# A change to a kernel

A Trainium2 kernel in raw Bass. Each change is traced through the code before it is run; then its result is given, and at the end why.

## The inputs

From the reference program:

~~~python
kernel_name = 'mk_hybrid_d1_jaxref_r8_c2da5f'
~~~

The reference program's inputs, by name, type and shape:

~~~text
L0_attn_a_x: float32 [16, 512, 128]
L0_attn_a_ln0_w: float32 [128]
L0_attn_a_ln0_b: float32 [128]
L0_attn_a_ln1_w: float32 [4, 128]
L0_attn_a_ln1_b: float32 [4, 128]
L0_attn_a_ln2_w: float32 [4, 128]
L0_attn_a_ln2_b: float32 [4, 128]
L0_attn_a_time_decay: float32 [4, 128]
L0_attn_a_time_first: float32 [4, 128]
L0_attn_a_tmk: float32 [4, 128]
L0_attn_a_tmv: float32 [4, 128]
L0_attn_a_tmr: float32 [4, 128]
L0_attn_a_Wk: float32 [4, 128, 128]
L0_attn_a_Wv: float32 [4, 128, 128]
L0_attn_a_Wr: float32 [4, 128, 128]
L0_attn_a_Wo: float32 [4, 128, 128]
L0_attn_a_cmk: float32 [4, 128]
L0_attn_a_cmr: float32 [4, 128]
L0_attn_a_Wck: float32 [4, 512, 128]
L0_attn_a_Wcv: float32 [4, 128, 512]
L0_attn_a_Wcr: float32 [4, 128, 128]
L0_attn_b_w_qkv: float32 [192, 128]
L0_attn_b_w_out: float32 [128, 64]
L0_attn_b_b_out: float32 [128]
L0_ffn_w_gate: float32 [352, 128]
L0_ffn_w_up: float32 [352, 128]
L0_ffn_w_down: float32 [128, 352]
~~~

## The kernel

This version passes the check below. Parts that the changes do not touch are left out, as marked.

~~~python
from contextlib import ExitStack
import concourse.bass as bass
from concourse import mybir
F32 = mybir.dt.float32
U32 = mybir.dt.uint32
I32 = mybir.dt.int32
ALU = mybir.AluOpType
ACT = mybir.ActivationFunctionType
AX = mybir.AxisListType.X
L, NB, T, C, F, I, D = 4, 16, 512, 128, 512, 352, 64
NT = T // 128
NR = L * NB
# ... lines 13 to 18 left out
SEED = LN2 * (127.0 - 0.04367744889921346)
CUBIC, LEAD = 0.9991106956842978, 1.000889996847986
CAP = 30.0
WK, WV, WR, WO, WCK, WCR, WCV, NW = 0, 1, 2, 3, 4, 8, 9, 13
# ... lines 23 to 29 stand in the diff
ATT_AT, FFN2_AT = FFN_AT + 16, FFN_AT + 25
TICKS = FFN2_AT + 35
class Waits:
    def __init__(self, engine):
        self.engine, self.seen = engine, {}
    def wait_ge(self, semaphore, value):
        if value > self.seen.get(semaphore, 0):
            self.seen[semaphore] = value
            self.engine.wait_ge(semaphore, value)
# ... lines 39 to 46 left out
class Bank:
    def __init__(self, ap):
        self.ap, self.until = ap, (None, 0)
    def hand_over(self, semaphore, value):
        before, self.until = self.until, (semaphore, value)
        return before
def hybrid_program(nc, x_in, weights, vecs, rows, fp4w, qkv, wout, mask, ident, out):
    ctx = ExitStack()
    with ctx:
# ... lines 56 to 59 left out
        def sem(name):
            return ctx.enter_context(nc.semaphore("s_" + name))
        class Norm:
            def __init__(self, name, size, lag=0, beside=None):
                self.size, self.lag = size, lag
                self.stats, self.z = sem(name + "_stats"), sem(name + "_z")
                if beside:
                    self.nr, self.st2, self.rs2, at = beside.nr, beside.st2, beside.rs2, NT
                else:
                    self.nr, at = sem(name + "_nr"), 0
# ... lines 70 to 73 left out
        W = sb("W", [128, L, NW * 128])
        W2 = sb("W2", [128, L, 128])
        vec = sb("vec", [128, NV, L])
        ew = sb("ew", [128, L])
        wneg = sb("wneg", [128, L])
        omt = sb("omt", [128, 3, L])
        row = sb("row", [128, 3, 128])
        WG = sb("WG", [128, I])
        WU = sb("WU", [128, I])
        WD = sb("WD", [128, 3, 128])
        wqkv = sb("wqkv", [64, 3, 128])
        AW = sb("AW", [128, 2, 128])
        wo_s = sb("wo_s", [64, 128])
        msk = sb("msk", [128, 128])
        idn = sb("idn", [128, 128])
# ... lines 89 to 91 left out
        bT, bK, bV, bO, bF0, bF1, bR, bKV = bank
        pT, pK, pV, pO, pF0, pF1, pR, pKV = [k.ap for k in bank]
# ... lines 94 to 99 left out
        dh1, dh2 = ring("dh1", 2, [128, T]), ring("dh2", 2, [128, T])
        xt, xk, xc, cr = [ring(k, 2, [128, T]) for k in ("xt", "xk", "xc", "cr")]
        kf = ring("kf", 3, [128, 4, T])
# ... lines 103 to 109 stand in the diff
        pM = ps[:, 6:8, 0:I]
        lent_T, lent_O, lent_V, lent_X, lent_Y, lent_M = {}, {}, {}, {}, {}, {}
        az, ax, av = z2, xc, sr
        WE = big[:, 0, :].rearrange("p (k c) -> p k c", k=4)
        P, PT = [kf[1], big], [kf[2], kf[0]]
        bS, pS, bY, pY = [bF0, bF1, bR, bF0], [pF0, pF1, pR, pF0], [bT, bO, bT, bO], [pT, pO, pT, pO]
        xi = ring("xi", 2, [128, T])
        iz = xi
# ... lines 118 to 122 left out
        n_2 = Norm("ln2", 3, LN2_LAG, n_1)
        n_f, n_a = Norm("ff", 2), Norm("at", 2)
        x_here = [sem(f"x_here{b}") for b in range(4)] + [sem(f"x_here{4 * b}_on") for b in range(1, 4)]
# ... lines 126 to 134 stand in the diff
            "pp", "d", "args", "argr", "ed", "ek", "er")]
        rv_done, s1_done, bb_done, aa_done, den_done, seed_done, y_done, ps_done, sq1_done = [sem(k) for k in (
            "rv", "s1", "bb", "aa", "den", "seed", "y", "ps", "sq1")]
        u_done, num_done, p_done, rwkv_done = [sem(k) for k in ("u", "num", "gated", "rwkv")]
        wo_mm, xa_done, turned2, h2_done, dh2_done, xk_done, xc_done = [sem(k) for k in (
            "wo_mm", "xa", "turned2", "h2", "dh2", "xk", "xc")]
        kf_mm, relu_done = [[sem(f"{k}{f}") for f in range(4)] for k in ("kf_mm", "relu")]
        sq_done = [sem("kfsq0"), sem("kfsq1")]
        cr_mm, cr_done, kv_mm, gate_done, x_done = [sem(k) for k in ("cr_mm", "cr", "kv_mm", "gate", "x")]
        q_steps, q_y, q_xq, q_turned, wg_done, wu_done, wd_done = [sem(k) for k in (
            "q_steps", "q_y", "q_xq", "q_turned", "wg", "wu", "wd")]
        aw_mm, aw_done = sem("aw_mm"), sem("aw")
        f_res, fx_am, fx_s, fx_ri, fx_y, fx_m, fx_t, fx_q, fx_xq, f_turned, fx_done = [sem(k) for k in (
            "f_res", "fx_am", "fx_s", "fx_ri", "fx_y", "fx_m", "fx_t", "fx_q", "fx_xq", "f_turned", "fx")]
        g_mm, u_mm, silu_done, hu_done, fh_am, fh_s, fh_ri = [sem(k) for k in (
            "g_mm", "u_mm", "silu", "hu", "fh_am", "fh_s", "fh_ri")]
        fh_y, fh_m, fh_t, fh_q, fh_xq = [[sem(f"{k}{half}") for half in range(2)] for k in ("fh_y", "fh_m", "fh_t", "fh_q", "fh_xq")]
        h_turned, hq_done = [[sem(f"{k}{n}") for n in range(3)] for k in ("h_turned", "hq")]
        fx_x, down_mm, f_x = sem("fx_x"), sem("down_mm"), sem("f_x")
        a_bias, a_turned, ax_done, ag_mm, av_mm, ag_done, av_done = [sem(k) for k in (
            "a_bias", "a_turned", "ax", "ag_mm", "av_mm", "ag", "av")]
        sim_mm, msk_done, amax_done, ap_done, ari_done, p_turned, pt_done, pv_mm, a_x = [sem(k) for k in (
            "sim_mm", "msk", "amax", "ap", "ari", "p_turned", "pt", "pv_mm", "a_x")]
        chunk = lambda a, j: a[:, j * 128:(j + 1) * 128]
        by_tok = lambda a: a[:, :].rearrange("p (j c) -> p j c", j=NT)
        to_toks = lambda k: row[:, k:k + 1, :].to_broadcast([128, NT, 128])
        blocks = lambda a: a.rearrange("p (k b) -> p k b", b=16)
        spread = lambda s, n: s.unsqueeze(2).to_broadcast([128, n, 16])
        w_of = lambda r, k: W[:, r // NB, k * 128:(k + 1) * 128]
        w2_of = lambda r: W2[:, r // NB, :]
        v_of = lambda r, k: vec[:, k, r // NB:r // NB + 1]
        col = lambda a, r: a[:, r // NB:r // NB + 1]
        halves = lambda a, k: a[:, k * 2 * I:(k + 1) * 2 * I]
# ... lines 168 to 173 stand in the diff
            return t - ATT_AT if ATT_AT <= t < ATT_AT + NB else None
        def vector():
            e = nc.vector
            w = Waits(e)
            def stats(g, n, src):
                w.wait_ge(g.nr, n + g.lag - g.size + 1)
                for k in range(NT // 2):
                    last = e.bn_stats(g.of(g.st, n)[:, 2 * k:2 * k + 2, :].rearrange("p a s -> p (a s)"),
                                      src[:, k * 256:(k + 1) * 256].rearrange("p (a c) -> p c a", a=2))
# ... lines 183 to 198 stand in the diff
                w.wait_ge(w_mixed, W_OPS * l + 1)
                e.tensor_scalar(wk(WV), wk(WV), vec[:, TMV, l:l + 1], None, ALU.mult).then_inc(w_mixed, 1)
                if l == 0:
                    for k, (matrix, mix) in enumerate(((WK, TMK), (WR, TMR))):
                        e.tensor_scalar(WE[:, 2 * k, :], wk(matrix), vec[:, mix, 0:1], None, ALU.mult)
                        e.tensor_scalar(WE[:, 2 * k + 1, :], wk(matrix), omt[:, mix - TMK, 0:1], None, ALU.mult).then_inc(we_done, 1)
            def block_max(am, values):
                return e.tensor_reduce(am, values, AX, ALU.max, apply_absolute_value=True)
            def block_scale(s, am):
                return e.tensor_scalar(s, am, SIXTH_UP, LEAST_UP, ALU.mult, ALU.max)
            def weights_scales(u):
                if u == 0:
                    w.wait_ge(fp4_here, 16)
                    am, s = [wsc[:, k, :] for k in range(2)]
                    block_max(am, blocks(qw)).then_inc(q_steps, 1)
                    w.wait_ge(q_steps, 1)
                    block_scale(s, am).then_inc(q_steps, 1)
                    w.wait_ge(q_steps, 2)
                    e.reciprocal(am, s).then_inc(q_steps, 1)
# ... lines 218 to 225 stand in the diff
                    w.wait_ge(q_steps, 5)
                    e.tensor_tensor(qt, qw, qm, ALU.add).then_inc(q_steps, 1)
                    w.wait_ge(q_steps, 6)
                    e.tensor_tensor(qt, qt, qm, ALU.subtract).then_inc(q_steps, 1)
            def init_stats(b):
                if 0 <= b < NB:
                    w.wait_ge(x_here[b if b < 4 else 3 + b // 4], 16 if b < 4 else 64)
                    stats(n_in, b, X[b])
            def init_affine(b):
# ... lines 235 to 246 stand in the diff
                    w.wait_ge(k_done, r - 1)
                    w.wait_ge(dh1_done, r + 1 - EARLY)
                    e.scalar_tensor_tensor(out=xt[r % 2][:, :], in0=dh1[r % 2][:, :], scalar=v_of(r, TMK), in1=h1[r % 3][:, 0:T],
                                           op0=ALU.mult, op1=ALU.add).then_inc(xt_done, 1)
            def mix_rt(r):
                if EARLY <= r < NR:
                    w.wait_ge(r_mm, r - 2)
                    w.wait_ge(dh1_done, r + 1 - EARLY)
                    e.scalar_tensor_tensor(out=sr[r % 3][:, :], in0=dh1[r % 2][:, :], scalar=v_of(r, TMR), in1=h1[r % 3][:, 0:T],
# ... lines 256 to 262 stand in the diff
                    e.tensor_tensor_scan(pp[r % 2][:, 1:T + 1], col(wneg, r).to_broadcast([128, T]), pK[:, :], -1e38,
                                         ALU.add, ALU.max).then_inc(pp_done, 1)
            def sub_d(r):
# ... lines 266 to 270 left out
            def arg_r(r):
                if 0 <= r < NR:
                    w.wait_ge(rwkv_done, r - 1)
                    w.wait_ge(d_done, r + 1)
                    e.tensor_scalar(er[r % 2][:, :], dd[r % 2][:, :], v_of(r, TF), CAP, ALU.add, ALU.min).then_inc(argr_done, 1)
            def mul_rv(r):
                if 0 <= r < NR:
# ... lines 278 to 280 left out
                    e.tensor_tensor(rv[r % 2][:, :], er[r % 2][:, :], pV[:, :], ALU.mult).then_inc(rv_done, 1)
            def mul_s1(r):
                if 0 <= r < NR:
# ... lines 284 to 286 left out
                    e.tensor_tensor(s1[r % 2][:, :], ed[r % 2][:, 1, :], pV[:, :], ALU.mult).then_inc(s1_done, 1)
            def scan_bb(r):
                if 0 <= r < NR:
# ... lines 290 to 292 left out
                    e.tensor_tensor_scan(bb[r % 2][:, 1:T + 1], pT[:, :], ed[r % 2][:, 1, :], 0.0,
                                         ALU.mult, ALU.add).then_inc(bb_done, 1)
            def scan_aa(r):
                if 0 <= r < NR:
# ... lines 297 to 299 left out
                    e.tensor_tensor_scan(aa[r % 2][:, 1:T + 1], pT[:, :], s1[r % 2][:, :], 0.0,
                                         ALU.mult, ALU.add).then_inc(aa_done, 1)
            def mul_u(r):
                if 0 <= r < NR:
                    w.wait_ge(sq1_done, r + 1)
                    w.wait_ge(ps_done, r + 1)
                    e.scalar_tensor_tensor(out=pO[:, :], in0=pO[:, :], scalar=CUBIC, in1=p[r % 2][:, :],
                                           op0=ALU.add, op1=ALU.mult).then_inc(u_done, 1)
            def gated(r):
                if 0 <= r < NR:
# ... lines 310 to 312 left out
                    e.scalar_tensor_tensor(out=p[r % 2][:, :], in0=pV[:, :], scalar=1.0, in1=rv[r % 2][:, :],
                                           op0=ALU.add, op1=ALU.mult).then_inc(p_done, 1)
            def rwkv(r):
                if 0 <= r < NR:
                    w.wait_ge(u_done, r + 1)
                    e.scalar_tensor_tensor(out=rc[r % 2][:, :], in0=er[r % 2][:, :], scalar=2.0, in1=pO[:, :],
                                           op0=ALU.subtract, op1=ALU.mult).then_inc(rwkv_done, 1)
            def add_xa(r):
                if 0 <= r < NR:
                    w.wait_ge(wo_mm, r + 1)
                    e.tensor_tensor(X[r % NB][:, :], X[r % NB][:, :], pO[:, :], ALU.add).then_inc(xa_done, 1)
# ... lines 324 to 327 left out
            def mix_k(r):
                if 0 <= r < NR:
                    w.wait_ge(kf_mm[3], r - 1)
                    w.wait_ge(dh2_done, r + 1)
                    e.scalar_tensor_tensor(out=xk[r % 2][:, :], in0=dh2[r % 2][:, :], scalar=v_of(r, CMK), in1=h2[r % 2][:, 0:T],
                                           op0=ALU.mult, op1=ALU.add).then_inc(xk_done, 1)
            def mix_r(r):
                if 0 <= r < NR:
                    w.wait_ge(cr_mm, r - 1)
                    w.wait_ge(dh2_done, r + 1)
                    e.scalar_tensor_tensor(out=xc[r % 2][:, :], in0=dh2[r % 2][:, :], scalar=v_of(r, CMR), in1=h2[r % 2][:, 0:T],
                                           op0=ALU.mult, op1=ALU.add).then_inc(xc_done, 1)
            def gate(r):
                if 0 <= r < NR:
                    w.wait_ge(cr_done, r + 1)
                    w.wait_ge(kv_mm, r + 1)
                    e.scalar_tensor_tensor(out=cr[r % 2][:, :], in0=cr[r % 2][:, :], scalar=1.0, in1=pKV[:, :],
                                           op0=ALU.add, op1=ALU.mult).then_inc(gate_done, 1)
# ... lines 346 to 370 left out
                    w.wait_ge(fx_t, n + 1)
                    e.scalar_tensor_tensor(out=fz[n % 3][:, 0:T], in0=pX[:, :], scalar=FLOOR, in1=fz[n % 3][:, 0:T],
                                           op0=ALU.max, op1=ALU.subtract).then_inc(fx_q, 1)
# ... lines 374 to 380 stand in the diff
                    e.tensor_tensor(hh[n % 3][:, j * I:(j + 1) * I], th[i % 2][:, 0:I], pU[j % 2][:, 0:I],
                                    ALU.mult).then_inc(hu_done, 1)
            def fh_max(n):
# ... lines 384 to 411 left out
            def a_mask(n, i):
                if n in range(NB):
                    last = chunk(pS[i], i)
                    w.wait_ge(att_here, 48)
                    w.wait_ge(sim_mm, NT * n + i + 1)
                    e.tensor_tensor(last, last, msk[:, :], ALU.add).then_inc(msk_done, 1)
# ... lines 418 to 427 left out
            def a_add(n):
                if n in range(NB):
# ... lines 430 to 432 left out
                    for j in range(NT):
                        last = e.scalar_tensor_tensor(
                            out=chunk(X[n], j), in0=chunk(pKV, j), scalar=sm[n % 2][:, 0, j:j + 1], in1=chunk(X[n], j),
                            op0=ALU.mult, op1=ALU.add)
                    last.then_inc(a_x, 1)
            prepare_vectors()
            for t in range(TICKS):
# ... lines 440 to 470 left out
                fh_add(ffn_job(t - 6), 0)
                init_affine(t - 1)
                mul_up(ffn_job(t - 5), 2)
# ... lines 474 to 486 stand in the diff
                mul_rv(t - 5)
                mul_s1(t - 5)
                fh_inverse(ffn_job(t - 5))
                a_mask(att_job(t - 5), 0)
        def gpsimd():
            e = nc.gpsimd
            w, own = Waits(e), Steps(sem("gpsimd_steps"))
            def constants():
                e.memset(mhalf[:, :], -0.5).then_inc(consts, 1)
                for bufs, value in ((h1, 0.0), (h2, 0.0), (pp, -1e38), (aa, 0.0), (bb, 0.0)):
                    for k in bufs:
                        e.memset(k[:, 0:1], value).then_inc(consts, 1)
            def roots(rs, st, done, scale=1.0, eps=EPS):
                k = st.shape[1]
                w.wait_ge(consts, PADS)
                e.tensor_scalar(rs[:, 2, :], st[:, :, 2], scale / 128.0, eps, ALU.mult, ALU.add).then_inc(*own.next())
                e.tensor_scalar(rs[:, 1, :], st[:, :, 1], -1.0, None, ALU.mult)
# ... lines 504 to 506 left out
                e.tensor_tensor(rs[:, 1, :], rs[:, 1, :], rs[:, 0, :], ALU.mult).then_inc(done, 1)
            def rsqrt(g, n, scale=1.0, eps=EPS):
                w.wait_ge(g.z, n - g.size + 1)
                w.wait_ge(g.stats, n + 1)
                roots(g.of(g.rs, n), g.of(g.st, n), g.nr, scale, eps)
# ... lines 512 to 514 left out
            def weights_divided(u):
                if u == 0:
                    w.wait_ge(q_steps, 3)
                    e.tensor_tensor(blocks(qw), blocks(qw), spread(wsc[:, 0, :], NQ // 16), ALU.mult).then_inc(q_y, 1)
            def weights_scaled(u):
                if u == 0:
                    w.wait_ge(q_steps, 7)
                    e.tensor_tensor(blocks(qw), blocks(qt), spread(wsc[:, 1, :], NQ // 16), ALU.mult).then_inc(q_xq, 1)
# ... lines 523 to 536 left out
            def add_den(r):
                if 0 <= r < NR:
                    w.wait_ge(rv_done, r + 1)
                    w.wait_ge(bb_done, r + 1)
                    e.tensor_tensor(er[r % 2][:, :], er[r % 2][:, :], bb[r % 2][:, 0:T], ALU.add).then_inc(den_done, 1)
            def add_num(r):
                if 0 <= r < NR:
                    w.wait_ge(rv_done, r + 1)
                    w.wait_ge(aa_done, r + 1)
                    e.tensor_tensor(rv[r % 2][:, :], rv[r % 2][:, :], aa[r % 2][:, 0:T], ALU.add).then_inc(num_done, 1)
            def mul_y(r):
                if 0 <= r < NR:
                    w.wait_ge(seed_done, r + 1)
                    e.tensor_tensor(er[r % 2][:, :], er[r % 2][:, :], rc[r % 2][:, :], ALU.mult).then_inc(y_done, 1)
            def scaled_p(r):
                if 0 <= r < NR:
                    w.wait_ge(p_done, r + 1)
                    w.wait_ge(seed_done, r + 1)
                    e.tensor_tensor(p[r % 2][:, :], p[r % 2][:, :], rc[r % 2][:, :], ALU.mult).then_inc(ps_done, 1)
# ... lines 556 to 561 left out
            def add_xb(r):
                if 0 <= r < NR:
                    w.wait_ge(gate_done, r + 1)
                    e.tensor_tensor(X[r % NB][:, :], X[r % NB][:, :], cr[r % 2][:, :], ALU.add).then_inc(x_done, 1)
            def add_res(n):
                if n in range(NB):
                    w.wait_ge(x_done, NR - NB + n + 1)
                    w.wait_ge(xi_here[n % 2], 16 * (n // 2 + 1))
                    e.tensor_tensor(X[n][:, :], X[n][:, :], xi[n % 2][:, :], ALU.add).then_inc(f_res, 1)
# ... lines 571 to 573 left out
            def fx_divided(n):
                if n in range(2 * NB):
                    w.wait_ge(fx_ri, n + 1)
                    e.tensor_tensor(blocks(fz[n % 3][:, 0:T]), blocks(fz[n % 3][:, 0:T]), spread(xsc[n % 2][:, 0, :], 32),
                                    ALU.mult).then_inc(fx_y, 1)
            def fx_scaled(n):
                if n in range(2 * NB):
                    w.wait_ge(fx_q, n + 1)
                    e.tensor_tensor(blocks(fz[n % 3][:, 0:T]), blocks(fz[n % 3][:, 0:T]), spread(xsc[n % 2][:, 1, :], 32),
                                    ALU.mult).then_inc(fx_xq, 1)
            def fh_divided(n, k):
                if n in range(2 * NB):
                    w.wait_ge(fh_ri, n + 1)
                    h = blocks(halves(hh[n % 3], k))
                    e.tensor_tensor(h, h, spread(hsc[n % 2][:, 0, k * 44:(k + 1) * 44], 44), ALU.mult).then_inc(fh_y[k], 1)
            def fh_scaled(n, k):
                if n in range(2 * NB):
                    w.wait_ge(fh_q[k], n + 1)
                    h = blocks(halves(hh[n % 3], k))
                    e.tensor_tensor(h, h, spread(hsc[n % 2][:, 1, k * 44:(k + 1) * 44], 44), ALU.mult).then_inc(fh_xq[k], 1)
# ... lines 594 to 596 left out
            def add_bias(n):
                if n in range(NB):
                    w.wait_ge(n_a.z, n + 1)
                    e.tensor_tensor(by_tok(X[n]), by_tok(X[n]), to_toks(2), ALU.add).then_inc(a_bias, 1)
            constants()
            for t in range(TICKS):
# ... lines 603 to 609 stand in the diff
                add_bias(att_job(t - 8))
                add_num(t - 8)
                fx_scaled(ffn_job(t - 6))
# ... lines 613 to 616 left out
                add_xb(t - 14)
                sub_dh(t - 11)
                rsqrts(t - 4)
# ... lines 620 to 626 stand in the diff
            def normalise(g, n, src, dst):
                rs = g.of(g.rs, n)
                w.wait_ge(g.nr, n + g.lag + 1)
                for j in range(NT):
                    last = e.activation(chunk(dst, j), chunk(src, j), ACT.Identity, bias=rs[:, 1, j:j + 1],
                                        scale=rs[:, 0, j:j + 1])
                last.then_inc(g.z, 1)
# ... lines 634 to 658 stand in the diff
                    normalise(n_1, r, X[r % NB], z1[r % 2])
            def keep_h1(r):
                if 0 <= r < NR:
                    w.wait_ge(consts, PADS)
# ... lines 663 to 668 left out
                    e.activation(h1[r % 3][:, 1:T + 1], pT[:, :], ACT.Identity, bias=v_of(r, LN1B),
                                 scale=v_of(r, LN1W)).then_inc(h1_done, 1)
            def tanh_r(r):
                if 0 <= r < NR:
                    w.wait_ge(*lent_V[r])
                    w.wait_ge(r_mm, r + 1)
# ... lines 675 to 681 stand in the diff
                    e.activation(ed[r % 2][:, 0, :], dd[r % 2][:, :], ACT.Relu, bias=col(ew, r))
                    e.activation(ed[r % 2][:, 1, :], dd[r % 2][:, :], ACT.Relu, bias=col(wneg, r), scale=-1.0).then_inc(args_done, 1)
            def exp_d(r):
                if 0 <= r < NR:
                    w.wait_ge(*lent_T[r])
                    w.wait_ge(args_done, r + 1)
                    e.activation(pT[:, :], ed[r % 2][:, 0, :], ACT.Exp, scale=-1.0).then_inc(ed_done, 1)
            def exp_k(r):
                if 0 <= r < NR:
                    w.wait_ge(args_done, r + 1)
                    e.activation(ed[r % 2][:, 1, :], ed[r % 2][:, 1, :], ACT.Exp, scale=-1.0).then_inc(ek_done, 1)
# ... lines 693 to 696 left out
            def seeds(r):
                if 0 <= r < NR:
                    w.wait_ge(wo_mm, r - 1)
                    w.wait_ge(den_done, r + 1)
                    e.activation(rc[r % 2][:, :], er[r % 2][:, :].bitcast(I32), ACT.Exp, bias=SEED,
                                 scale=-LN2 / 2.0 ** 23).then_inc(seed_done, 1)
# ... lines 703 to 711 left out
            def keep_h2(r):
                if 0 <= r < NR:
# ... lines 714 to 716 left out
                    e.activation(h2[r % 2][:, 1:T + 1], pT[:, :], ACT.Identity, bias=v_of(r, LN2B),
                                 scale=v_of(r, LN2W)).then_inc(h2_done, 1)
            def relu(r, f):
                if 0 <= r < NR:
                    w.wait_ge(kv_mm, r - 2)
# ... lines 722 to 729 left out
            def tanh_c(r):
                if 0 <= r < NR:
                    w.wait_ge(x_done, r - 1)
                    w.wait_ge(cr_mm, r + 1)
                    e.activation(cr[r % 2][:, :], pR[:, :], ACT.Tanh, scale=0.5).then_inc(cr_done, 1)
# ... lines 735 to 742 left out
            def keep_fx(n):
                if n in range(2 * NB):
# ... lines 745 to 748 left out
                    e.activation(fx[n % 2][:, :], pT[:, :], ACT.Copy).then_inc(fx_done, 1)
            def silu(n, j):
                if n in range(2 * NB):
# ... lines 752 to 755 left out
                    e.activation(th[i % 2][:, 0:I], pG[j % 2][:, 0:I], ACT.Silu).then_inc(silu_done, 1)
            def fx_magic(n):
                if n in range(2 * NB):
                    w.wait_ge(*lent_X[n])
                    w.wait_ge(fx_y, n + 1)
                    e.activation(pX[:, :], fz[n % 3][:, 0:T], ACT.Abs, scale=STEP).then_inc(fx_m, 1)
            def fh_magic(n, k):
                if n in range(2 * NB):
# ... lines 764 to 766 left out
                    e.activation(pM, by_two(halves(hh[n % 3], k)), ACT.Abs, scale=STEP).then_inc(fh_m[k], 1)
            def keep_hq(n, i):
                if n in range(2 * NB):
                    o, k = KC[i]
                    w.wait_ge(kv_mm, NR)
# ... lines 772 to 775 left out
                    e.activation(hq[n % 2][i][0:k, :], (pT, pO, pV)[i][0:k, :], ACT.Copy).then_inc(hq_done[i], 1)
            def put_x(n):
                if n in range(2 * NB):
                    w.wait_ge(*lent_Y[n])
                    w.wait_ge(a_x if n >= NB else f_res, n % NB + 1)
                    e.activation(pX[:, :], X[n % NB][:, :], ACT.Copy).then_inc(fx_x, 1)
            def keep_x(n):
                if n in range(2 * NB):
                    w.wait_ge(down_mm, n + 1)
                    e.activation(X[n % NB][:, :], pX[:, :], ACT.Copy).then_inc(f_x, 1)
# ... lines 786 to 790 left out
            def keep_ax(n):
                if n in range(NB):
                    w.wait_ge(cr_mm, NR)
# ... lines 794 to 796 left out
                    e.activation(ax[n % 2][:, :], pT[:, :], ACT.Copy).then_inc(ax_done, 1)
            def keep_ag(n):
                if n in range(NB):
                    w.wait_ge(sim_mm, NT * n - NT)
                    w.wait_ge(ag_mm, n + 1)
                    e.activation(ag[n % 2][:, :], pK[:, :], ACT.Copy, scale=0.125).then_inc(ag_done, 1)
            def keep_av(n):
                if n in range(NB):
# ... lines 805 to 807 left out
                    e.activation(av[n % 3][:, :], pV[:, :], ACT.Copy).then_inc(av_done, 1)
            def a_exp(n, i):
                if n in range(NB):
                    size, s = (i + 1) * 128, sm[n % 2]
                    w.wait_ge(kv_mm, NR)
# ... lines 813 to 816 left out
            def keep_pt(n, j):
                if n in range(NB):
                    w.wait_ge(pv_mm, n - 1)
                    w.wait_ge(p_turned, NT * n + j + 1)
                    e.activation(PT[n % 2][:, j, j * 128:T], pY[j][:, j * 128:T], ACT.Copy).then_inc(pt_done, 1)
            prepare_vectors()
            for t in range(TICKS):
# ... lines 824 to 836 left out
                keep_x(ffn_job(t - 9))
                relu(t - 11, 3)
                keep_pt(att_job(t - 7), 0)
# ... lines 840 to 846 stand in the diff
                keep_pt(att_job(t - 7), 3)
                keep_ag(att_job(t - 5))
                a_exp(att_job(t - 6), 1)
# ... lines 850 to 869 left out
        def tensor():
            e = nc.tensor
            w = Waits(e)
            def turn(dst, src, done):
# ... lines 874 to 899 stand in the diff
                    w.wait_ge(*bT.hand_over(h1_done, r + 1))
                    w.wait_ge(n_1.z, r + 1)
                    turn(pT, z1[r % 2], turned1)
            def keys(r):
                if 0 <= r < NR:
                    w.wait_ge(*bK.hand_over(d_done, r + 1))
                    w.wait_ge(w_here[r // NB], 16)
                    if r < EARLY:
                        w.wait_ge(we_done, 1)
# ... lines 909 to 914 left out
            def values(r):
                if 0 <= r < NR:
                    w.wait_ge(*bV.hand_over(s1_done, r + 1))
                    w.wait_ge(w_mixed, W_OPS * (r // NB + 1))
# ... lines 919 to 921 left out
            def receptance(r):
                if 0 <= r < NR:
                    w.wait_ge(*bR.hand_over(sr_done, r + 1))
                    if r < EARLY:
                        w.wait_ge(we_done, 2)
# ... lines 927 to 932 left out
            def lend_T(r):
                if 0 <= r < NR:
                    lent_T[r] = bT.hand_over(aa_done, r + 1)
            def lend_V(r):
                if 0 <= r < NR:
                    lent_V[r] = bV.hand_over(p_done, r + 1)
            def lend_O(r):
                if 0 <= r < NR:
                    lent_O[r] = bO.hand_over(rwkv_done, r + 1)
            def output(r):
                if 0 <= r < NR:
                    w.wait_ge(*bO.hand_over(xa_done, r + 1))
                    w.wait_ge(rwkv_done, r + 1)
                    for j in range(NT):
                        last = e.matmul(chunk(pO, j), chunk(rc[r % 2], j), w_of(r, WO), start=True, stop=True)
                    last.then_inc(wo_mm, 1)
            def turn2(r):
                if 0 <= r < NR:
                    w.wait_ge(*bT.hand_over(h2_done, r + 1))
                    w.wait_ge(n_2.z, r + 1)
                    turn(pT, z2[r % 2], turned2)
            def ff_keys(r, f):
                if 0 <= r < NR:
                    w.wait_ge(xk_done, r + 1)
                    w.wait_ge(*(bF0, bF1)[f % 2].hand_over(relu_done[f], r + 1))
                    e.matmul((pF0, pF1)[f % 2][:, :], w_of(r, WCK + f), xk[r % 2][:, :], start=True, stop=True).then_inc(kf_mm[f], 1)
            def ff_gate(r):
                if 0 <= r < NR:
                    w.wait_ge(*bR.hand_over(cr_done, r + 1))
                    w.wait_ge(xc_done, r + 1)
                    for j in range(NT):
                        last = e.matmul(chunk(pR, j), chunk(xc[r % 2], j), w_of(r, WCR), start=True, stop=True)
                    last.then_inc(cr_mm, 1)
            def ff_values(r, half):
                if 0 <= r < NR:
                    if half == 0:
                        w.wait_ge(*bKV.hand_over(gate_done, r + 1))
                    w.wait_ge(sq_done[half], r + 1)
                    for f in (2 * half, 2 * half + 1):
                        for j in range(NT):
                            last = e.matmul(chunk(pKV, j), kf[r % 3][:, f, j * 128:(j + 1) * 128], w_of(r, WCV + f),
                                            start=f == 0 and j == 0, stop=f == 3, skip_group_check=True)
                    if half:
                        last.then_inc(kv_mm, 1)
            def f_turn(n):
                if n in range(2 * NB):
                    w.wait_ge(*bT.hand_over(fx_done, n + 1))
                    w.wait_ge(fx_xq, n + 1)
                    turn(pT, fz[n % 3], f_turned)
# ... lines 982 to 984 left out
            def lend_Y(n):
                if n in range(2 * NB):
                    lent_Y[n] = bX.hand_over(f_x, n + 1)
            def lend_M(n, k):
                if n in range(2 * NB):
                    lent_M[n, k] = bR.hand_over(fh_q[k], n + 1), bKV.hand_over(fh_q[k], n + 1)
            def f_gate(n, j):
                if n in range(2 * NB):
                    w.wait_ge(wg_done, 1)
                    w.wait_ge(*bG[j % 2].hand_over(silu_done, NT * n + j + 1))
                    w.wait_ge(fx_done, n + 1)
                    e.matmul(pG[j % 2][:, 0:I], chunk(fx[n % 2], j), WG[:, :], start=True, stop=True).then_inc(g_mm, 1)
            def f_up(n, j):
                if n in range(2 * NB):
                    w.wait_ge(wu_done, 1)
                    w.wait_ge(*bU[j % 2].hand_over(hu_done, NT * n + j + 1))
                    w.wait_ge(fx_done, n + 1)
                    e.matmul(pU[j % 2][:, 0:I], chunk(fx[n % 2], j), WU[:, :], start=True, stop=True).then_inc(u_mm, 1)
            def h_turn(n, i):
                if n in range(2 * NB):
                    o, k = KC[i]
                    w.wait_ge(*(bT, bO, bV)[i].hand_over(hq_done[i], n + 1))
                    w.wait_ge(fh_xq[0], n + 1)
                    w.wait_ge(fh_xq[1], n + 1)
                    for j in range(NT):
                        last = e.transpose((pT, pO, pV)[i][0:k, j * 128:(j + 1) * 128],
                                           hh[n % 3][:, j * I + o:j * I + o + k], idn[:, :])
                    last.then_inc(h_turned[i], 1)
            def down(n):
                if n in range(2 * NB):
                    w.wait_ge(fx_x, n + 1)
                    w.wait_ge(wd_done, 1)
                    for i in range(3):
                        w.wait_ge(hq_done[i], n + 1)
                    for j in range(NT):
                        for i, (o, k) in enumerate(KC):
                            last = e.matmul(chunk(pX, j), hq[n % 2][i][0:k, j * 128:(j + 1) * 128], WD[0:k, i, :],
                                            start=False, stop=i == 2, skip_group_check=True)
                    last.then_inc(down_mm, 1)
            def a_turn(n):
                if n in range(NB):
                    w.wait_ge(*bT.hand_over(ax_done, n + 1))
                    w.wait_ge(n_a.z, n + 1)
                    turn(pT, az[n % 2], a_turned)
            def a_keys(n):
                if n in range(NB):
                    w.wait_ge(aw_done, 1)
                    w.wait_ge(*bK.hand_over(ag_done, n + 1))
                    w.wait_ge(ax_done, n + 1)
                    e.matmul(pK[:, :], AW[:, 0, :], ax[n % 2][:, :], start=True, stop=True).then_inc(ag_mm, 1)
            def a_values(n):
                if n in range(NB):
                    w.wait_ge(aw_done, 1)
                    w.wait_ge(*bV.hand_over(av_done, n + 1))
                    w.wait_ge(ax_done, n + 1)
                    for j in range(NT):
                        last = e.matmul(chunk(pV, j), chunk(ax[n % 2], j), AW[:, 1, :], start=True, stop=True)
                    last.then_inc(av_mm, 1)
            def similarity(n, i):
                if n in range(NB):
                    size = (i + 1) * 128
                    w.wait_ge(*bS[i].hand_over(ap_done, NT * n + i + 1))
# ... lines 1047 to 1049 left out
            def p_turn(n, j):
                if n in range(NB):
                    w.wait_ge(*bY[j].hand_over(pt_done, NT * n + j + 1))
                    w.wait_ge(ap_done, NT * n + NT)
                    for i in range(j, NT):
                        last = e.transpose(chunk(pY[j], i), P[n % 2][:, i, j * 128:(j + 1) * 128], idn[:, :])
                    last.then_inc(p_turned, 1)
            def p_values(n):
                if n in range(NB):
                    w.wait_ge(*bKV.hand_over(a_x, n + 1))
                    w.wait_ge(av_done, n + 1)
                    w.wait_ge(pt_done, NT * n + NT)
                    for i in range(NT):
                        for j in range(i + 1):
                            last = e.matmul(chunk(pKV, i), PT[n % 2][:, j, i * 128:(i + 1) * 128], chunk(av[n % 3], j),
                                            start=j == 0, stop=j == i)
                    last.then_inc(pv_mm, 1)
            for t in range(TICKS):
# ... lines 1068 to 1074 stand in the diff
                f_gate(ffn_job(t - 6), 2)
                ff_keys(t - 11, 1)
                lend_V(t - 7)
                f_turn(ffn_job(t - 5))
# ... lines 1079 to 1113 left out
        def sync():
            e = nc.sync
            w = Waits(e)
            for b in range(NB):
                e.dma_start(by_tok(X[b]), x_in[b].rearrange("(j p) c -> p j c", p=128)).then_inc(x_here[b if b < 4 else 3 + b // 4], 16)
# ... lines 1119 to 1133 stand in the diff
                w.wait_ge(f_x, NB + n + 1)
                e.dma_start(out[n].rearrange("(j p) c -> p j c", p=128), by_tok(X[n])).then_inc(stored, 16)
            w.wait_ge(stored, 16 * NB)
# ... lines 1137 to 1141 left out
def kernel(**inputs):
# ... lines 1143 to 1148 left out
    wcv = t("Wcv").reshape(L, 4, 128, C).transpose(0, 2, 1, 3).reshape(L, 128, 4 * C)
    weights = np.concatenate([t("Wk"), t("Wv"), t("Wr"), t("Wo"), t("Wck"), t("Wcr"), wcv], axis=2).transpose(1, 0, 2)
    vecs = np.stack([a(n) for n in ("ln1_w", "ln1_b", "ln2_w", "ln2_b", "time_decay", "time_first", "tmk", "tmv",
                                    "tmr", "cmk", "cmr")]).transpose(2, 0, 1)
    rows = np.stack([np.broadcast_to(v, (128, 128)) for v in (a("ln0_w"), a("ln0_b"), g["L0_attn_b_b_out"])], axis=1)
    def chunks(w):
        p = np.zeros((384, 128), w.dtype)
        p[:I] = w
        return p.reshape(3, 128, 128).transpose(1, 0, 2).reshape(128, 384)
    fp4w = np.concatenate([chunks(g["L0_ffn_w_gate"]), chunks(g["L0_ffn_w_up"]), g["L0_ffn_w_down"]], axis=1)
    mask = np.where(np.tril(np.ones((128, 128), bool)), np.float32(0), np.float32(-1e30)).astype(np.float32)
    arrays = {
        "x_in": g["L0_attn_a_x"], "weights": weights, "vecs": vecs, "rows": rows, "fp4w": fp4w,
        "qkv": g["L0_attn_b_w_qkv"].reshape(3, D, C).transpose(1, 0, 2), "wout": g["L0_attn_b_w_out"].T, "mask": mask,
# ... lines 1163 to 1171 left out
~~~

## The check

Each version is built for the chip and then run in the instruction-level simulator with its race detector on. The run must end, and the outputs must be finite and agree with the reference within bounds. A version can fail by a data race, a semaphore race, a deadlock, NaN or inf, wrong values, a read of memory that it has not written, or a refusal by the build. The simulator fills memory that was never written with NaN and refuses most reads of bytes that still belong to an earlier tile.

## Change 1, to the kernel above

~~~diff
--- before.py
+++ after.py
@@ -23,7 +23,7 @@
 LN1W, LN1B, LN2W, LN2B, TD, TF, TMK, TMV, TMR, CMK, CMR, NV = range(12)
 Q_G, Q_U, Q_D, NQ = 0, 384, 768, 1120
 KC = [(0, 128), (128, 128), (256, 96)]
-Q_AT = 58
+PREPARE_AT = (0, 12, 18, 26)
 FFN_AT = NR + 5
 LN2_LAG = 6
 EARLY = 10
@@ -103,7 +103,7 @@
         big = sb("big", [128, 4, T])
         Wl = [W[:, l, :] for l in range(L)]
         hh = [Wl[k][:, 0:NT * I] for k in range(3)]
-        qw, qm, qt = Wl[0][:, 0:NQ], Wl[1][:, 0:NQ], Wl[2][:, 0:NQ]
+        qw, qm, qt = Wl[1][:, 0:NQ], Wl[2][:, 0:NQ], Wl[3][:, 0:NQ]
         hq = [[Wl[3][:, k * T:(k + 1) * T] for k in range(3)], [ed[0][:, 0, :], ed[0][:, 1, :], ed[1][:, 0, :]]]
         fz, fx, th = z1 + [h1[0][:, 0:T]], dd, er
         bX, pX, bG, pG, bU, pU = bK, pK, [bV, bF0], [pV, pF0], [bO, bF1], [pO, pF1]
@@ -126,9 +126,8 @@
         w_here = [sem(f"w_here{l}") for l in range(L)]
         small_here, att_here, fp4_here, stored = sem("small_here"), sem("att_here"), sem("fp4_here"), sem("stored")
         xi_here = [sem("xi_here0"), sem("xi_here1")]
-        consts, ew_done, wneg_done, omt_done, w_mixed, we_done = [sem(k) for k in (
-            "consts", "ew", "wneg", "omt", "w_mixed", "we")]
-        in_w, in_x = sem("in_w"), sem("in_x")
+        consts, ew_done, vecs_done, w_mixed, we_done = [sem(k) for k in ("consts", "ew", "vecs", "w_mixed", "we")]
+        in_x = sem("in_x")
         turned1, h1_done, dh1_done, xt_done, xr_done, k_done, v_mm, r_mm, sr_done = [sem(k) for k in (
             "turned1", "h1", "dh1", "xt", "xr", "k", "v_mm", "r_mm", "sr")]
         pp_done, d_done, args_done, argr_done, ed_done, ek_done, er_done = [sem(k) for k in (
@@ -168,6 +167,7 @@
         by_two = lambda a: a.rearrange("p (a b) -> p a b", a=2)
         PADS = 1 + 11
         W_OPS = 4
+        VECS = 2
         def ffn_job(t):
             return t - FFN_AT if FFN_AT <= t < FFN_AT + NB else t - FFN2_AT + NB if FFN2_AT <= t < FFN2_AT + NB else None
         def att_job(t):
@@ -183,16 +183,16 @@
                 last.then_inc(g.stats, 1)
             def prepare_vectors():
                 w.wait_ge(small_here, 48)
-                e.tensor_scalar(omt[:, :, :], vec[:, TMK:TMR + 1, :], -1.0, 1.0, ALU.mult, ALU.add).then_inc(omt_done, 1)
+                e.tensor_scalar(omt[:, :, :], vec[:, TMK:TMR + 1, :], -1.0, 1.0, ALU.mult, ALU.add).then_inc(vecs_done, 1)
                 w.wait_ge(ew_done, 1)
-                e.tensor_scalar(wneg[:, :], ew[:, :], -1.0, None, ALU.mult).then_inc(wneg_done, 1)
+                e.tensor_scalar(wneg[:, :], ew[:, :], -1.0, None, ALU.mult).then_inc(vecs_done, 1)
             def prepare(u):
-                if u in (0, 4, 8, 12):
-                    prepare_layer(u // 4)
+                if u in PREPARE_AT:
+                    prepare_layer(PREPARE_AT.index(u))
             def prepare_layer(l):
                 wk = lambda k, n=1: W[:, l, k * 128:(k + n) * 128]
                 w.wait_ge(w_here[l], 16)
-                w.wait_ge(omt_done, 1)
+                w.wait_ge(vecs_done, 1)
                 e.tensor_scalar(W2[:, l, :], wk(WV), omt[:, TMV - TMK, l:l + 1], None, ALU.mult).then_inc(w_mixed, 1)
                 e.tensor_scalar(wk(WO), wk(WO), -0.5 * LEAD, None, ALU.mult).then_inc(w_mixed, 1)
                 e.tensor_scalar(wk(WCV, 4), wk(WCV, 4), 0.5, None, ALU.mult).then_inc(w_mixed, 1)
@@ -218,8 +218,6 @@
             def weights_rounded(u):
                 if u == 0:
                     w.wait_ge(q_y, 1)
-                    w.wait_ge(kv_mm, 3 * NB)
-                    w.wait_ge(cr_mm, 3 * NB)
                     e.tensor_scalar(qm.bitcast(U32), qw.bitcast(U32), 0x7F800000, None, ALU.bitwise_and).then_inc(q_steps, 1)
                     w.wait_ge(q_steps, 4)
                     e.tensor_scalar(qm, qm, 1.0, MAGIC, ALU.max, ALU.mult).then_inc(q_steps, 1)
@@ -235,12 +233,12 @@
                 if 0 <= b < NB:
                     w.wait_ge(small_here, 48)
                     w.wait_ge(n_in.z, b + 1)
-                    e.tensor_tensor(by_tok(iz[b % 2]), by_tok(iz[b % 2]), to_toks(0), ALU.mult).then_inc(in_w, 1)
-                    w.wait_ge(in_w, b + 1)
+                    e.tensor_tensor(by_tok(iz[b % 2]), by_tok(iz[b % 2]), to_toks(0), ALU.mult).then_inc(in_x, 1)
+                    w.wait_ge(in_x, 2 * b + 1)
                     e.tensor_tensor(by_tok(X[b]), by_tok(iz[b % 2]), to_toks(1), ALU.add).then_inc(in_x, 1)
             def bn1(r):
                 if 0 <= r < NR:
-                    w.wait_ge(in_x if r < NB else x_done, r % NB + 1 if r < NB else r - NB + 1)
+                    w.wait_ge(in_x if r < NB else x_done, 2 * r + 2 if r < NB else r - NB + 1)
                     stats(n_1, r, X[r % NB])
             def mix_t(r):
                 if EARLY <= r < NR:
@@ -256,7 +254,7 @@
                                            op0=ALU.mult, op1=ALU.add).then_inc(xr_done, 1)
             def scan_pp(r):
                 if 0 <= r < NR:
-                    w.wait_ge(wneg_done, 1)
+                    w.wait_ge(vecs_done, VECS)
                     w.wait_ge(consts, PADS)
                     w.wait_ge(d_done, r - 1)
                     w.wait_ge(k_done, r + 1)
@@ -374,7 +372,6 @@
             def mul_up(n, j):
                 if n in range(2 * NB):
                     i = NT * n + j
-                    w.wait_ge(q_turned, 3)
                     w.wait_ge(h_turned[2], n - 2)
                     w.wait_ge(u_mm, i + 1)
                     w.wait_ge(silu_done, i + 1)
@@ -474,13 +471,13 @@
                 fx_scale(ffn_job(t - 2))
                 mul_up(ffn_job(t - 5), 3)
                 fh_sub(ffn_job(t - 6), 0)
-                weights_scales(t - Q_AT + 4)
+                weights_scales(t - 2)
                 fh_max(ffn_job(t - 5))
                 mix_r(t - 9)
                 mix_rt(t - 5)
                 fx_inverse(ffn_job(t - 2))
                 prepare(t - 2)
-                weights_rounded(t - Q_AT - 3)
+                weights_rounded(t - 4)
                 fh_scale(ffn_job(t - 5))
                 mix_k(t - 9)
                 fh_add(ffn_job(t - 6), 1)
@@ -603,7 +600,7 @@
                 sub_dh1(t - 6)
                 add_res(ffn_job(t + 4))
                 mul_y(t - 9)
-                weights_divided(t - Q_AT - 2)
+                weights_divided(t - 5)
                 a_rsqrt(att_job(t - 5))
                 fh_scaled(ffn_job(t - 9), 0)
                 scaled_p(t - 9)
@@ -620,7 +617,7 @@
                 init_rsqrt(t - 2)
                 fh_divided(ffn_job(t - 8), 1)
                 f_rsqrt(ffn_job(t - 2))
-                weights_scaled(t - Q_AT - 5)
+                weights_scaled(t - 8)
         def scalar():
             e = nc.scalar
             w = Waits(e)
@@ -634,25 +631,23 @@
             def prepare_vectors():
                 w.wait_ge(small_here, 48)
                 e.activation(ew[:, :], vec[:, TD, :], ACT.Exp).then_inc(ew_done, 1)
-            def weights_kept():
-                for n, (dst, scale, done) in enumerate(((WG, 1.0, wg_done), (WU, 1.0, wu_done))):
+            def weights_kept(u, n):
+                if u == 0:
                     w.wait_ge(q_turned, n + 1)
-                    e.activation(dst[:, :], pT[:, 0:I], ACT.Copy, scale=scale).then_inc(done, 1)
-                w.wait_ge(q_turned, 3)
-                for n, (o, k) in enumerate(KC):
-                    last = e.activation(WD[0:k, n, :], pT[0:k, o:o + 128], ACT.Copy)
-                last.then_inc(wd_done, 1)
-            def folded_kept():
-                w.wait_ge(aw_mm, 1)
-                e.activation(AW[:, :, :], pT[:, 0:256].rearrange("p (a b) -> p a b", a=2), ACT.Copy).then_inc(aw_done, 1)
+                    if n < 2:
+                        e.activation((WG, WU)[n][:, :], pT[:, 0:I], ACT.Copy).then_inc((wg_done, wu_done)[n], 1)
+                    else:
+                        for m, (o, k) in enumerate(KC):
+                            last = e.activation(WD[0:k, m, :], pT[0:k, o:o + 128], ACT.Copy)
+                        last.then_inc(wd_done, 1)
+            def folded_kept(u):
+                if u == 0:
+                    w.wait_ge(aw_mm, 1)
+                    e.activation(AW[:, :, :], pT[:, 0:256].rearrange("p (a b) -> p a b", a=2), ACT.Copy).then_inc(aw_done, 1)
             def init_z(b):
                 if 0 <= b < NB:
-                    w.wait_ge(in_x, b - 1)
+                    w.wait_ge(in_x, 2 * b - 2)
                     normalise(n_in, b, X[b], iz[b % 2])
-            def weights_out(u):
-                if u == 0:
-                    weights_kept()
-                    folded_kept()
             def norm1(r):
                 if 0 <= r < NR:
                     w.wait_ge(turned1, r - 1)
@@ -675,7 +670,7 @@
                     e.activation(pV[:, :], pR[:, :], ACT.Tanh, scale=0.5).then_inc(sr_done, 1)
             def args(r):
                 if 0 <= r < NR:
-                    w.wait_ge(wneg_done, 1)
+                    w.wait_ge(vecs_done, VECS)
                     w.wait_ge(s1_done, r - 1)
                     w.wait_ge(bb_done, r - 1)
                     w.wait_ge(d_done, r + 1)
@@ -840,7 +835,10 @@
                 keep_pt(att_job(t - 7), 1)
                 a_exp(att_job(t - 6), 0)
                 keep_av(att_job(t - 6))
-                weights_out(t - Q_AT - 15)
+                weights_kept(t - 8, 0)
+                weights_kept(t - 9, 1)
+                weights_kept(t - 10, 2)
+                folded_kept(t - 3)
                 norm2(t - 9)
                 square(t - 11, 0)
                 keep_pt(att_job(t - 7), 2)
@@ -874,26 +872,23 @@
                 for j in range(NT):
                     last = e.transpose(chunk(dst, j), chunk(src, j), idn[:, :])
                 last.then_inc(done, 1)
-            def weights_turned():
-                w.wait_ge(q_xq, 1)
-                for n, (off, done) in enumerate(((Q_G, wg_done), (Q_U, wu_done))):
-                    w.wait_ge(*bT.hand_over(done, 1))
+            def weights_turned(u, n):
+                if u == 0:
+                    w.wait_ge(q_xq, 1)
+                    w.wait_ge(*bT.hand_over((wg_done, wu_done, wd_done)[n], 1))
+                    off = (Q_G, Q_U, Q_D)[n]
                     for o, k in KC:
-                        last = e.transpose(pT[:, o:o + k], qw[0:k, off + o:off + o + 128], idn[0:k, 0:k])
+                        if n < 2:
+                            last = e.transpose(pT[:, o:o + k], qw[0:k, off + o:off + o + 128], idn[0:k, 0:k])
+                        else:
+                            last = e.transpose(pT[0:k, o:o + 128], qw[:, off + o:off + o + k], idn[:, :])
                     last.then_inc(q_turned, 1)
-                w.wait_ge(*bT.hand_over(wd_done, 1))
-                for o, k in KC:
-                    last = e.transpose(pT[0:k, o:o + 128], qw[:, Q_D + o:Q_D + o + k], idn[:, :])
-                last.then_inc(q_turned, 1)
-            def folded():
-                w.wait_ge(att_here, 48)
-                w.wait_ge(*bT.hand_over(aw_done, 1))
-                e.matmul(pT[:, 0:128], wqkv[:, 0, :], wqkv[:, 1, :], start=True, stop=True)
-                e.matmul(pT[:, 128:256], wqkv[:, 2, :], wo_s[:, :], start=True, stop=True).then_inc(aw_mm, 1)
-            def weights_in(u):
+            def folded(u):
                 if u == 0:
-                    weights_turned()
-                    folded()
+                    w.wait_ge(att_here, 48)
+                    w.wait_ge(*bT.hand_over(aw_done, 1))
+                    e.matmul(pT[:, 0:128], wqkv[:, 0, :], wqkv[:, 1, :], start=True, stop=True)
+                    e.matmul(pT[:, 128:256], wqkv[:, 2, :], wo_s[:, :], start=True, stop=True).then_inc(aw_mm, 1)
             def turn1(r):
                 if 0 <= r < NR:
                     w.wait_ge(small_here, 48)
@@ -1068,7 +1063,10 @@
                 lend_T(t - 7)
                 f_gate(ffn_job(t - 6), 1)
                 keys(t - 6)
-                weights_in(t - Q_AT - 16)
+                weights_turned(t - 9, 0)
+                weights_turned(t - 10, 1)
+                weights_turned(t - 11, 2)
+                folded(t - 3)
                 ff_keys(t - 11, 0)
                 f_up(ffn_job(t - 6), 1)
                 lend_X(ffn_job(t - 4))
@@ -1119,15 +1117,18 @@
                 if b == 0:
                     for d, s in ((vec[:, :, :], vecs), (row[:, :, :], rows), (idn[:, :], ident)):
                         e.dma_start(d, s).then_inc(small_here, 16)
-                if b % 4 == 1:
-                    e.dma_start(W[:, b // 4, :], weights[:, b // 4, :]).then_inc(w_here[b // 4], 16)
-            for d, s in ((wqkv[:, :, :], qkv), (wo_s[:, :], wout), (msk[:, :], mask)):
-                e.dma_start(d, s).then_inc(att_here, 16)
-            w.wait_ge(kv_mm, NB)
-            w.wait_ge(cr_mm, NB)
-            e.dma_start(qw, fp4w).then_inc(fp4_here, 16)
+                if b == 1:
+                    e.dma_start(W[:, 0, :], weights[:, 0, :]).then_inc(w_here[0], 16)
+                if b == 2:
+                    for d, s in ((wqkv[:, :, :], qkv), (wo_s[:, :], wout), (msk[:, :], mask)):
+                        e.dma_start(d, s).then_inc(att_here, 16)
+                if b == 3:
+                    e.dma_start(qw, fp4w).then_inc(fp4_here, 16)
+            w.wait_ge(q_turned, 3)
+            for l in range(1, L):
+                e.dma_start(W[:, l, :], weights[:, l, :]).then_inc(w_here[l], 16)
             for n in range(NB):
-                w.wait_ge(in_x, NB)
+                w.wait_ge(in_x, 2 * NB)
                 w.wait_ge(f_res, n - 1)
                 e.dma_start(by_tok(xi[n % 2]), x_in[n].rearrange("(j p) c -> p j c", p=128)).then_inc(xi_here[n % 2], 16)
             for n in range(NB):
~~~

### Trace

**Step 1. The diff in order.**
- `Q_AT` goes; `PREPARE_AT = (0, 12, 18, 26)` arrives.
- `qw, qm, qt` move from `Wl[0..2]` to `Wl[1..3]`.
- `omt_done` and `wneg_done` merge into `vecs_done`; `in_w` merges into `in_x`, now two counts per block.
- `prepare` layers 1 to 3 move from u = 4, 8, 12 to 12, 18, 26.
- `weights_rounded` loses its `kv_mm` and `cr_mm` waits; `mul_up` loses `q_turned, 3`.
- The FP4 chain moves: vector ticks 2 and 4, gpsimd ticks 5 and 8.
- `weights_kept` runs on scalar at ticks 8, 9, 10 and `folded_kept` at 3; `weights_turned` runs on tensor at 9, 10, 11 and `folded` at 3. All use bank `bT`.
- The sync queue loads W layer 0, the attention constants and `fp4w` early, and loads layers 1 to 3 after `q_turned` 3.

**Step 2. `vecs_done`.** Vector increments it at the `omt` write (1) and, after `ew_done`, at the `wneg` write (2). `prepare_layer` waits for 1 and reads only `omt`. `scan_pp` and `args` wait for `VECS` = 2 and read `wneg`. Could value 1 come from the `wneg` write? Both increments sit on VectorE, whose queue the Trainium skill ("PSUM — Partial Sum Buffer") calls strict FIFO. `wneg` is issued second, so 1 always means `omt`. `args` also reads `ew`; `wneg` was issued after the wait on `ew_done`, so 2 covers it.

**Step 3. `in_x`.** Block b gives 2b+1 at the multiply and 2b+2 at the add.
- b = 0: the multiply gives 1, the wait is `2 * b + 1` = 1, the add gives 2. `bn1(0)` waits for 2.
- b = 7: 15, wait 15, then 16; `bn1(7)` waits for 16.
- b = 15: 31, 32; `bn1(15)` waits for 32.

`init_z(b)` reuses `iz[b % 2]` and needs the add of b-2, whose count is 2(b-2)+2 = 2b-2, as written. The `xi` load needs every read of `iz` finished: `2 * NB` = 32. The vector operation after the wait is the only source of the next count, so no wait can be met by a different one.

**Step 4. FP4 bytes before the W loads.** `NQ` = 1120 floats fit in a layer of 13·128 = 1664. Does any W DMA land under them? The loop now issues only `W[:, 0, :]` at b = 1; `fp4w` goes into layer 1 at b = 3. Layers 1 to 3 are issued after `w.wait_ge(q_turned, 3)`.

The chain: `fp4_here` 16 → vector `q_steps` 1 to 3 → gpsimd `q_y` → vector writes `qm` in layer 2 and `qt` in layer 3, `q_steps` 4 to 7 → gpsimd waits for 7, reads `qt`, writes `qw`, raises `q_xq` → tensor waits for `q_xq`, reads `qw`, raises `q_turned`. `qm` is last read by the subtract that gives 7. Every access is behind `q_turned` 3, and all three increments are on in-order transposes. The reloads are ordered after all users.

**Step 5. The removed `kv_mm`/`cr_mm` waits.** They protected live weights of `Wl[1]` and `Wl[2]`. At vector tick 4 no weight has been loaded in layers 1 to 3, and no matmul has read them: `keys(16)`, the first use of layer 1, is at tensor tick 22. Nothing remains for those waits to hold back.

**Step 6. Later layers.** `prepare(t - 2)` handles layer 1 at vector tick 14, layer 2 at 20, layer 3 at 28. `keys` needs them at tensor ticks 22, 38, 54, and `values` waits for `w_mixed` 4(r//16+1): 8, 12, 16. The prepare order is still 0, 1, 2, 3, so `W_OPS * l + 1` still names the right operation. `w_here[1]` needs `q_turned` 3 at tensor tick 11, ahead of vector tick 14.

**Step 7. `mul_up` without `q_turned`.** It writes `hh` in `Wl[0..2]`. The FP4 data is gone by then. The first write, n = 0, waits for `u_mm` 1. That matmul is on the in-order tensor queue behind all readers of those layers: its `fx` derives from `f_res`, which waits for `x_done` 49, past r = 47. The layer DMAs were waited for by `prepare_layer` on vector itself. `f_gate` still waits for `wg_done`, `f_up` for `wu_done`, `down` for `wd_done`. `hq` in `Wl[3]` is guarded by `kv_mm, NR`.

**Step 8. Does vector tick 4 block gpsimd tick 5?** `weights_rounded` (vector tick 4) waits for `q_y`, raised at gpsimd tick 5. Is that a cycle? Earlier in vector tick 4, `init_affine(3)` needs `n_in.z` 4, hence `init_rsqrt(3)`, which is at gpsimd tick 5 and printed after `weights_divided`. Vector cannot reach the rounding before gpsimd has issued the division, and the division needs only `q_steps` 3 from vector tick 2. The gpsimd counter is simply one ahead. `weights_scaled` at gpsimd 8 needs vector tick 4, which lies behind.

**Step 9. Bank `bT`.** `folded` at tensor tick 3 waits for `att_here` 48, which comes from unconditional DMAs, and `folded_kept` is at scalar tick 3. Neither has an older r ≥ 0 user printed before it. At tensor tick 9, `lend_T(2)` opens the tick and hands over `aa_done` 3; `weights_turned(…, 0)` then waits for `aa_done` 3. That needs `exp_d(2)` on scalar, while scalar tick 8 stops in `weights_kept(…, 0)` for `q_turned` 1. If `exp_d(2)` stood after it, the engines would lock.

The printed `mul_s1(t - 5)` puts s1(2) at the end of vector tick 7, and it needs `exp_k(2)`, so the exponentials of r = 2 belong around scalar tick 7 or the start of 8, probably ahead of the keep. The calls of `exp_d`, `turn1`, `turn2` and `scan_aa` are left out, so the order is likely rather than shown. The offset scalar t / tensor t+1 is the one the old `weights_out`/`weights_in` had (73/74), and all three pairs keep it (8/9, 9/10, 10/11). Each next holder waits for `wg_done`, `wu_done` or `wd_done`, so no overwrite of `pT` is possible.

**Step 10. Operands.** The transposes keep their shapes: the third chunk is 96 wide, and `pT[0:k, o:o + 128]` ends at 384. `qw` columns end at 768+352 = 1120. `idn` is covered by `turn1`'s `small_here` wait earlier on tensor, since `lend_T(2)` presupposes earlier turns. `folded` does not read `idn`. Where `wsc` lives is left out; if it is its own buffer, nothing else touches it. No buffer grows and the semaphore count falls by two.

**Step 11. Weighing.** No printed line shows a fault. The riskiest new access is the layer 1 to 3 load over `qw/qm/qt`, closed by `w.wait_ge(q_turned, 3)`. The remaining doubt is a `bT` deadlock around ticks 8 to 11, or a hidden alias of `wsc`. The forecast is that the version will pass.

Verdict before the run: it passes the check (chance of passing: 82 in 100).

### Result

The version passed the check.

## Why change 1 passed

A near version deadlocked:

~~~text
DeadlockException: Deadlock detected!
simulate(): machine quiescent with 28 timeline(s) still parked — deadlock:
  core 0 I-11555: parked on SemWait { wait: SyncWait { sync_type: semaphore, id: 188, ant_name: Some("s_q_steps"), wait_mode: sem_ge_imm, wait_value: Some(3), wait_reg: None }, receive_overhead_ns: 35 }
  core 0 I-14324: parked on SemWait { wait: SyncWait { sync_type: semaphore, id: 102, ant_name: Some("s_in_nr"), wait_mode: sem_ge_imm, wait_value: Some(2), wait_reg: None }, receive_overhead_ns: 8 }
[cut]
~~~

From that version to this one:

~~~diff
--- before.py
+++ after.py
@@ -24,5 +24,5 @@
 Q_G, Q_U, Q_D, NQ = 0, 384, 768, 1120
 KC = [(0, 128), (128, 128), (256, 96)]
-PREPARE_AT = (0, 8, 16, 24)
+PREPARE_AT = (0, 12, 18, 26)
 FFN_AT = NR + 5
 LN2_LAG = 6
@@ -601,5 +601,5 @@
                 add_res(ffn_job(t + 4))
                 mul_y(t - 9)
-                weights_divided(t - 3)
+                weights_divided(t - 5)
                 a_rsqrt(att_job(t - 5))
                 fh_scaled(ffn_job(t - 9), 0)
@@ -618,5 +618,5 @@
                 fh_divided(ffn_job(t - 8), 1)
                 f_rsqrt(ffn_job(t - 2))
-                weights_scaled(t - 5)
+                weights_scaled(t - 8)
         def scalar():
             e = nc.scalar
@@ -836,7 +836,7 @@
                 a_exp(att_job(t - 6), 0)
                 keep_av(att_job(t - 6))
-                weights_kept(t - 6, 0)
-                weights_kept(t - 6, 1)
-                weights_kept(t - 7, 2)
+                weights_kept(t - 8, 0)
+                weights_kept(t - 9, 1)
+                weights_kept(t - 10, 2)
                 folded_kept(t - 3)
                 norm2(t - 9)
@@ -1064,7 +1064,7 @@
                 f_gate(ffn_job(t - 6), 1)
                 keys(t - 6)
-                weights_turned(t - 6, 0)
-                weights_turned(t - 6, 1)
-                weights_turned(t - 7, 2)
+                weights_turned(t - 9, 0)
+                weights_turned(t - 10, 1)
+                weights_turned(t - 11, 2)
                 folded(t - 3)
                 ff_keys(t - 11, 0)
~~~

The easiest place to break is gpsimd's `weights_divided`, which waits for `q_steps` 3. Vector raises that count in `weights_scales(t - 2)` at tick 2, but the same tick first runs `init_affine(1)`, which waits for `n_in.z` 2. Scalar gives that only after `n_in.nr` reaches 2, and `init_rsqrt(t - 2)` on gpsimd supplies it at tick 3, printed after the division.

The near version called `weights_divided(t - 3)`: gpsimd stopped at tick 3 in front of the `init_rsqrt(1)` that vector needed. The message shows both ends, `s_q_steps` at 3 (likely gpsimd) and `s_in_nr` at 2 (likely scalar in `normalise`). Vector's own wait is in the cut part.

`weights_divided(t - 5)` keeps this right: `init_rsqrt(1)` and `init_rsqrt(2)` are issued before the division, so vector can finish tick 2. The other direction closes too. Vector's `weights_rounded(t - 4)` waits for `q_y`, and the tick-5 division needs only vector tick 2.

The deciding rule comes from the code and the message: a wait blocks everything later in its engine's stream, so the producer chain must not pass through a later call there. The other moved calls were not run separately.

On a chip. No chip run of this version is shown, and a pass in the simulator leaves that open.

The trace in hindsight. The forecast was right. Step 8 decided it, asking about the very pair of engines that locked in the near version. It is incomplete, though: it says "the division needs only `q_steps` 3 from vector tick 2" without following that tick to `init_affine(1)` and `init_rsqrt(1)` at gpsimd tick 3, the link that makes tick 3 fatal and tick 5 safe. Step 11 ranked the layer loads and `bT` above it. Step 9 rested on left-out calls for `exp_d` and its neighbours, step 10 on the unseen `wsc` and on earlier turns. The pass settles the `bT` deadlock doubt and shows no harmful `wsc` alias in the simulator.

To carry over. When one-off work is slotted into a software-pipelined tick loop, trace each cross-engine wait back through the calls the producer makes earlier in that tick, and check that none needs a call placed after the wait on the waiting engine.
